# A change to a kernel

A Trainium2 kernel in Tile for eight cores. Each change is traced through the code before it is run; then its result is given, and at the end why.

## The inputs

From the reference program:

~~~python
kernel_name = 'mk_seq_postln_d1_jaxref_r8_12b81b'
~~~

The reference program's inputs, by name, type and shape, before any split over the cores:

~~~text
L0_attn_x: bfloat16 [16, 512, 128]
L0_attn_W1_q: bfloat16 [64, 256]
L0_attn_W2_q: bfloat16 [64, 256]
L0_attn_W1_k: bfloat16 [64, 128]
L0_attn_W2_k: bfloat16 [64, 128]
L0_attn_Wv: bfloat16 [128, 128]
L0_attn_bv: bfloat16 [128]
L0_attn_Wo: bfloat16 [128, 128]
L0_attn_bo: bfloat16 [128]
L0_ffn_Wg_s: bfloat16 [256, 128]
L0_ffn_Wu_s: bfloat16 [256, 128]
L0_ffn_Wd_s: bfloat16 [128, 256]
L0_ffn_Wg: bfloat16 [8, 256, 128]
L0_ffn_Wu: bfloat16 [8, 256, 128]
L0_ffn_Wd: bfloat16 [8, 128, 256]
L0_ffn_Wr: bfloat16 [8, 128]
L0_ffn_rb: bfloat16 [8]
~~~

## The kernel

This version passes the check below.

~~~python
import concourse.bass as bass
import concourse.tile as tile
from concourse import mybir
from concourse.masks import make_identity
BF = mybir.dt.bfloat16
F16 = mybir.dt.float16
F32 = mybir.dt.float32
ALU = mybir.AluOpType
ACT = mybir.ActivationFunctionType
AX = mybir.AxisListType
SCALE = 6.0 ** -0.5
def input_shard_spec():
    return {"L0_attn_x": (("core_a", "core_b", "hbm"), None, None)}
def view(ap, off, dims):
    return bass.AP(ap.tensor, ap.offset + off, [list(ap.ap[0])] + [list(d) for d in dims])
def kernel(tc, ins, outs):
    nc = tc.nc
    out = outs[0]
    x = ins["L0_attn_x"]
    V, S, G, PE = nc.vector, nc.scalar, nc.gpsimd, nc.tensor
    NB, T, D, H, E = 2, 512, 128, 16, 8
    with (
        tc.sbuf_pool(name="const", bufs=1) as cp,
        tc.sbuf_pool(name="work", bufs=2) as wp,
        tc.sbuf_pool(name="work1", bufs=1) as w1,
        tc.sbuf_pool(name="pp", bufs=2) as pp,
        tc.sbuf_pool(name="ffn", bufs=4) as fp,
        tc.psum_pool(name="ps", bufs=5) as ps,
        tc.psum_pool(name="po", bufs=1) as po,
        tc.psum_pool(name="pm", bufs=2) as pm,
    ):
        xT = cp.tile([128, NB, 16 + T], BF, name="xT")
        wq = cp.tile([128, 256], BF, name="wq")
        wk = cp.tile([128, 128], BF, name="wk")
        wvT = cp.tile([128, 128], BF, name="wvT")
        woT = cp.tile([128, 128], BF, name="woT")
        wgT = cp.tile([128, 9, 2, 128], BF, name="wgT")
        wuT = cp.tile([128, 9, 2, 128], BF, name="wuT")
        wdT = cp.tile([128, 2, 9, 128], BF, name="wdT")
        wrb = cp.tile([8, 128], BF, name="wrb")
        rb_b = cp.tile([128, E], BF, name="rb_b")
        bo_b = cp.tile([128, D], BF, name="bo_b")
        avg = cp.tile([128, 128], BF, name="avg")
        bv_c = cp.tile([128, 1], BF, name="bv_c")
        def tr(dst, src):
            nc.sync.dma_start_transpose(out=dst, in_=src)
        tr(xT[:, 0, 16:16 + T], x[0])
        S.dma_start(out=wq[0:64], in_=ins["L0_attn_W1_q"][:, :])
        nc.sync.dma_start(out=wk[0:64], in_=ins["L0_attn_W1_k"][:, :])
        S.dma_start(out=wq[64:128], in_=ins["L0_attn_W2_q"][:, :])
        nc.sync.dma_start(out=wk[64:128], in_=ins["L0_attn_W2_k"][:, :])
        tr(wvT[:], ins["L0_attn_Wv"][:, :])
        tr(xT[:, 1, 16:16 + T], x[1])
        tr(woT[:], ins["L0_attn_Wo"][:, :])
        for nm, dst in (("Wu", wuT), ("Wg", wgT)):
            tr(dst[:, 0].rearrange("p a i -> p (a i)"), ins["L0_ffn_%s_s" % nm][:, :])
            tr(dst[:, 1:9].rearrange("p e a i -> p (e a i)"), ins["L0_ffn_" + nm][:].rearrange("e h d -> (e h) d"))
        tr(wdT[:, :, 0], ins["L0_ffn_Wd_s"][:, :])
        tr(wdT[:, :, 1:9].rearrange("p a e i -> p a (e i)"), ins["L0_ffn_Wd"][:].rearrange("e i h -> (e i) h"))
        S.preload_act_table_set("natural_log_exp_and_others")
        idb = cp.tile([128, 128], BF, name="idb")
        idh = cp.tile([128, 128], F16, name="idh")
        make_identity(nc, idb[:])
        make_identity(nc, idh[:])
        idf = cp.tile([128, 128], F32, name="idf")
        ones = cp.tile([128, 1], BF, name="ones")
        G.memset(ones[:], 1.0)
        G.memset(avg[:], 1.0 / 128)
        I32 = mybir.dt.int32
        wrank = cp.tile([128, 4, E], I32, name="wrank")
        for e in range(E):
            G.memset(wrank[:, :, e], E - 1 - e)
        G.memset(xT[:, :, 0:16], 0.0)
        wqm = cp.tile([128, 2, 64], BF, name="wqm")
        wqp = cp.tile([128, 2, 64], BF, name="wqp")
        wkm = cp.tile([128, 2, 64], BF, name="wkm")
        pw = pm.tile([128, 3, 128], BF, name="w_ps", tag="m")
        PE.transpose(pw[:, 0], wq[:, 0:128], idb[:])
        PE.transpose(pw[:, 1], wq[:, 128:256], idb[:])
        PE.transpose(pw[:, 2], wk[:], idb[:])
        for w, dst in ((0, wqm), (1, wqp), (2, wkm)):
            for hf in range(2):
                (S.copy if w == 2 else V.tensor_copy)(
                    dst[:, hf].rearrange("p (k c h) -> p k c h", k=2, c=4),
                    pw[:, w].rearrange("p (k f h c) -> p k f c h", k=2, f=2, c=4)[:, :, hf])
        q_all = cp.tile([128, NB, 2, 4, 2, 128], F16, name="q_all")
        V.memset(q_all[:].bitcast(F32), 0.0)
        for b in range(NB):
            for hf in range(2):
                for w, v in ((0, -1.0), (1, 1.0)):
                    G.memset(q_all[:, b, hf, :, w, 0:64].rearrange("p i (h c) -> p i h c", c=8)[:, :, :, 6], v)
        hmask = cp.tile([128, 8], F32, name="hmask")
        G.memset(hmask[:], 1.0)
        G.affine_select(out=hmask[:], in_=hmask[:], pattern=[[-8, 8]], compare_op=ALU.is_ge, fill=0.0,
                        base=0, channel_multiplier=1)
        G.affine_select(out=hmask[:], in_=hmask[:], pattern=[[8, 8]], compare_op=ALU.is_ge, fill=0.0,
                        base=7, channel_multiplier=-1)
        G.dma_start(out=bv_c[:], in_=ins["L0_attn_bv"][:].rearrange("(p o) -> p o", o=1))
        G.dma_start(out=bo_b[:], in_=ins["L0_attn_bo"][:].partition_broadcast(128))
        G.dma_start(out=wrb[:], in_=ins["L0_ffn_Wr"][:, :])
        G.dma_start(out=rb_b[:], in_=ins["L0_ffn_rb"][:].partition_broadcast(128))
        vx = cp.tile([128, NB, H, 4, 9], F16, name="vx")
        G.memset(vx[:, :, :, :, 8], 1.0)
        qT = cp.tile([128, NB, 2, T], F16, name="qT")
        kms = cp.tile([128, 4, 8, T], F16, name="kms")
        for n in (1, 2, 3):
            G.memset(kms[:, n].bitcast(F32), 0.0)
        kM = {}
        n2_all = cp.tile([128, 4, 8, 8], F32, name="n2_all")
        rp_all = cp.tile([128, 4, 8, 8], F32, name="rp_all")
        flag = cp.tile([1, 1], mybir.dt.int32, name="flag")
        cws = cp.tile([128, NB, 4, E], F16, name="cws")
        xes = cp.tile([128, NB, E, T], F16, name="xes")
        o_sb = cp.tile([128, 4, NB, 2, 64], F16, name="o_sb")
        x2T = cp.tile([128, NB, T], F16, name="x2T")
        bv_f = cp.tile([128, 1], F32, name="bv_f")
        wrT = cp.tile([128, E], F32, name="wrT")
        def small_setup():
            V.tensor_copy(idf[:], idb[:])
            V.tensor_copy(bv_f[:], bv_c[:])
            pr = pm.tile([128, 1024], BF, name="m_ps", tag="m")
            PE.transpose(pr[:, 0:8], wrb[:], idb[0:8, 0:8])
            V.tensor_copy(wrT[:], pr[:, 0:8])
        def proj(dst, b, hf):
            for i in range(4):
                xi = xT[:, b, 16 + i * 128:16 + (i + 1) * 128]
                PE.matmul(dst[:, i, 0:64], lhsT=xi, rhs=wqm[:, hf], start=True, stop=False, skip_group_check=True)
                PE.matmul(dst[:, i, 0:64], lhsT=xT[:, b, 15 + i * 128:15 + (i + 1) * 128], rhs=wqp[:, hf],
                          start=False, stop=True, skip_group_check=True)
                PE.matmul(dst[:, i, 64:128], lhsT=xi, rhs=wkm[:, hf], start=True, stop=True, skip_group_check=True)
        def values(b):
            pj = pm.tile([128, 4, 128], F32, name="m_ps", tag="m")
            for i in range(4):
                PE.matmul(pj[:, i], lhsT=xT[:, b, 16 + i * 128:16 + (i + 1) * 128], rhs=wvT[:],
                          start=True, stop=True, skip_group_check=True)
            V.tensor_copy(vx[:, b, :, :, 0:8].rearrange("p h i d -> p i h d"), pj[:].rearrange("p i (h d) -> p i h d", d=8))
        def rsqrt(dst, v, n):
            h = wp.tile([128, n], mybir.dt.int32, name="nr_i%d" % n)
            t = wp.tile([128, n], F32, name="nr_t%d" % n)
            V.tensor_scalar(h[:], v.bitcast(mybir.dt.int32), 1, None, ALU.logical_shift_right)
            V.tensor_scalar(dst.bitcast(mybir.dt.int32), h[:], -1.0, float(0x5F3759DF), ALU.mult, ALU.add)
            for _ in range(2):
                V.tensor_tensor(t[:], dst, dst, ALU.mult)
                V.scalar_tensor_tensor(t[:], t[:], -0.5, v, ALU.mult, ALU.mult)
                V.scalar_tensor_tensor(dst, t[:], 1.5, dst, ALU.add, ALU.mult)
        def lines(b, hf):
            first = b == 0 and hf == 0
            pj = pm.tile([128, 4, 128], F32, name="m_ps", tag="m")[:]
            proj(pj, b, hf)
            t1 = w1.tile([128, 8, 6, 8], F32, name="t1", tag="ev%d" % max(0, 2 * b + hf - 1))
            t2 = wp.tile([128, 8, 6, 8], F32, name="t2")
            pr_sb = wp.tile([128, 4, 128], F32, name="pr_sb")
            (S.copy if b == 0 else V.tensor_copy)(pr_sb[:], pj)
            pr_ = pr_sb[:].rearrange("p i (w k c h) -> p (i w) k c h", w=2, k=2, c=4)
            idx = 0
            for i in range(3):
                n = 3 - i
                pi = pr_[:, :, 0, i:i + 1, :].broadcast_to([128, 8, n, 8])
                ri = pr_[:, :, 1, i:i + 1, :].broadcast_to([128, 8, n, 8])
                V.tensor_tensor(t1[:, :, idx:idx + n], pi, pr_[:, :, 1, i + 1:4, :], ALU.mult)
                V.tensor_tensor(t2[:, :, idx:idx + n], ri, pr_[:, :, 0, i + 1:4, :], ALU.mult)
                idx += n
            L = wp.tile([128, 8, 6, 8], F32, name="L")
            V.tensor_tensor(L[:], t1[:], t2[:], ALU.subtract)
            sq = wp.tile([128, 8, 6, 8], F32, name="sq")
            if first:
                S.square(sq[:], L[:])
            else:
                V.tensor_tensor(sq[:], L[:], L[:], ALU.mult)
            n2, rp = n2_all[:, 2 * b + hf], rp_all[:, 2 * b + hf]
            V.tensor_reduce(n2, sq[:].rearrange("p u c h -> p u h c"), AX.X, ALU.add)
            rm = wp.tile([128, 4, 8], F32, name="rm")
            if first:
                V.tensor_scalar(n2, n2, 1e-24, 65536.0, ALU.max, ALU.mult)
                S.activation(rp, n2, ACT.Ln)
                S.activation(rp, rp, ACT.Exp, scale=-0.5)
                V.tensor_scalar(rp, rp, 256.0, None, ALU.mult)
            else:
                V.tensor_scalar(n2, n2, 1e-24, None, ALU.max)
                rsqrt(rp.rearrange("p u h -> p (u h)"), n2.rearrange("p u h -> p (u h)"), 64)
            V.tensor_scalar(rm[:], rp.rearrange("p (i w) h -> p i w h", w=2)[:, :, 1], -1.0, None, ALU.mult)
            qv = q_all[:, b, hf, :, :, 0:64].rearrange("p i w (h c) -> p i w c h", c=8)
            Lv = L[:].rearrange("p (i w) c h -> p i w c h", w=2)
            rv = rp.rearrange("p (i w) h -> p i w h", w=2)
            V.tensor_tensor(qv[:, :, 0, 0:6], Lv[:, :, 0],
                            rv[:, :, 0].unsqueeze(2).broadcast_to([128, 4, 6, 8]), ALU.mult)
            for c0, st in ((0, 5), (2, 1), (1, 3)):
                rr = rm[:] if c0 == 1 else rv[:, :, 1]
                src = L[:].rearrange("p (i w) c h -> p i w c h", w=2)[:, :, 1, c0 + st::-st]
                V.tensor_tensor(qv[:, :, 1, 5 - c0 - st:6 - c0:st], src[:, :, 0:2],
                                rr.unsqueeze(2).broadcast_to([128, 4, 2, 8]), ALU.mult)
            if first:
                G.tensor_scalar(n2, n2, 1.0 / 65536.0, None, ALU.mult)
            yield
            km = kms[:, 2 * b + hf]
            kM[b, hf] = km
            pk = pm.tile([128, 512], F16, name="k_ps", tag="m")
            pq = pm.tile([128, 4, 128], F16, name="q_ps", tag="m")
            kT = wp.tile([128, 512], F16, name="kT")
            def ktr(i):
                PE.transpose(pk[:, i * 128:(i + 1) * 128], q_all[:, b, hf, i, 1], idh[:])
            ktr(0)
            for i in range(4) if first else ():
                PE.transpose(pq[:, i], q_all[:, b, hf, i, 0], idh[:])
            for i in range(1, 4):
                ktr(i)
            for i in () if first else range(4):
                PE.transpose(pq[:, i], q_all[:, b, hf, i, 0], idh[:])
            if first:
                S.copy(qT[:, b, hf], pq[:].rearrange("p i t -> p (i t)"))
                for c0, c1 in ((0, 128), (128, 512)):
                    V.tensor_copy(kT[:, c0:c1], pk[:, c0:c1])
                    for h in (0, 1):
                        V.tensor_scalar(km[:, h, c0:c1], kT[:, c0:c1], hmask[:, h:h + 1], None, ALU.mult)
                yield
                hs_ = (4, 5, 2, 3, 6, 7)
            else:
                with tc.high_priority(offset=1000):
                    V.tensor_copy(kT[:], pk[:])
                    for h in (4, 5, 2, 3, 6, 7) if b == 0 else (0, 1, 4, 5, 2, 3, 6, 7):
                        nc.sync.dma_start(out=km[8 * h:8 * h + 8, h], in_=kT[8 * h:8 * h + 8])
                    V.tensor_copy(qT[:, b, hf], pq[:].rearrange("p i t -> p (i t)"))
                    for h in (0, 1) if b == 0 else ():
                        V.tensor_scalar(km[:, h], kT[:], hmask[:, h:h + 1], None, ALU.mult)
                hs_ = ()
            for h in hs_:
                V.tensor_scalar(km[:, h], kT[:], hmask[:, h:h + 1], None, ALU.mult)
            yield
        last_exp = {}
        off = {0: 0, 1: 512, 3: 896, 2: 1024}
        units = [(b, gp, pr, k) for b in range(NB) for gp in range(2) for pr in range(2) for k in range(5)]
        banks, pts, oaccs = {}, {}, {}
        def emit_qk(n):
            b, gp, pr, k = units[n]
            def qk(dst, gi, hh, j):
                PE.matmul(dst, lhsT=kM[b, gp][:, gi * 4 + 2 * pr + hh, j * 128:(j + 1) * 128],
                          rhs=qT[:, b, gp, j * 128:T], start=True, stop=True, skip_group_check=True)
            st = [ps.tile([128, 512], F32, name="s_ps", tag="s") for _ in range(2)]
            for hh in range(2):
                if k == 4:
                    for gi in range(2):
                        qk(st[hh][:, 256 * gi:256 * gi + 256], gi, hh, 2)
                elif k % 2 == 0:
                    qk(st[hh][:], k // 2, hh, 0)
                else:
                    qk(st[hh][:, 0:384], k // 2, hh, 1)
                    qk(st[hh][:, 384:512], k // 2, hh, 3)
            banks[n] = st
        def emit_exp(n):
            b, gp, pr, k = units[n]
            if k == 0:
                pts[n // 5] = pp.tile([128, 2, 2, 1280], F16, name="p_t", tag="p%d" % pr)
            pt = pts[n // 5]
            st = banks.pop(n)
            for hh in range(2):
                if k == 4:
                    last_exp[b] = S.activation(pt[:, :, hh, 1024:1280], st[hh][:].rearrange("p (g c) -> p g c", g=2),
                                               ACT.Exp, scale=SCALE)
                else:
                    c = 512 * (k % 2)
                    S.activation(pt[:, k // 2, hh, c:c + 512], st[hh][:], ACT.Exp, scale=SCALE)
            if k == 4:
                blk, pat = pt[:, :, :, 1024:1152], [[0, 2], [0, 2], [1, 128]]
            elif k % 2 == 0:
                blk, pat = pt[:, k // 2, :, 0:128], [[0, 2], [1, 128]]
            else:
                blk = pt[:, k // 2, :, 512:1280].rearrange("p h (u c) -> p h u c", c=384)[:, :, :, 0:128]
                pat = [[0, 2], [0, 2], [1, 128]]
            G.affine_select(out=blk, in_=blk, pattern=pat, compare_op=ALU.is_ge,
                            fill=0.0, base=0, channel_multiplier=-1)
        def emit_av(grp, hd):
            b, gp, pr, _ = units[5 * grp]
            gi, hh = divmod(hd, 2)
            if pr == 0 and hd == 0:
                oaccs[b, gp] = po.tile([128, 4, 8 * 9], F32, name="o_acc", tag="o")
            oacc, pt = oaccs[b, gp], pts[grp]
            h8 = gi * 4 + 2 * pr + hh
            h = gp * 8 + h8
            for i in range(4):
                for j in range(i + 1):
                    o0 = off[j] + 128 * (i - j)
                    PE.matmul(oacc[:, i, h8 * 9:h8 * 9 + 9], lhsT=pt[:, gi, hh, o0:o0 + 128],
                              rhs=vx[:, b, h, j], start=(j == 0), stop=(j == i), skip_group_check=True)
            if pr == 1 and hd == 3:
                ov = oacc[:].rearrange("p i (h d) -> p i h d", d=9)
                rs = wp.tile([128, 4, 8], F32, name="rs")
                with tc.high_priority(offset=1000):
                    V.reciprocal(rs[:], ov[:, :, :, 8])
                    V.tensor_tensor(o_sb[:, :, b, gp].rearrange("p i (h d) -> p i h d", d=8),
                                    ov[:, :, :, 0:8], rs[:].unsqueeze(3).broadcast_to([128, 4, 8, 8]), ALU.mult)
        eps = cp.tile([128, 1], F32, name="eps")
        G.memset(eps[:], 1e-5)
        mhalf = cp.tile([128, 4], F32, name="mhalf")
        G.memset(mhalf[:], -0.5)
        def layernorm(src, dst, n, act=0, gap=0):
            st = wp.tile([128, n, 6], F32, name="st%d" % n)
            mv = wp.tile([128, n, 2], F32, name="mv%d" % n)
            for i in range(n):
                V.bn_stats(st[:, i], src[:, i])
            for i in range(n):
                V.bn_aggr(mv[:, i], st[:, i])
            rstd = wp.tile([128, n], F32, name="rstd%d" % n)
            if act:
                for _ in range(act):
                    yield
                S.activation(rstd[:], mv[:, :, 1], ACT.Ln, bias=eps[:, 0:1])
                S.activation(rstd[:], rstd[:], ACT.Exp, scale=-0.5)
            else:
                v = wp.tile([128, n], F32, name="var%d" % n)
                V.tensor_scalar(v[:], mv[:, :, 1], 1e-5, None, ALU.add)
                G.tensor_tensor(rstd[:], v[:], mhalf[:, 0:n], ALU.pow)
                for _ in range(gap):
                    yield
            for i in range(n):
                V.tensor_scalar(dst[:, i], src[:, i], mv[:, i, 0:1], rstd[:, i:i + 1], ALU.subtract, ALU.mult)
        def post_attn(b, W):
            late = b == 1
            pt = pm.tile([128, 1024], F16, name="m_ps", tag="m")
            for i in range(4):
                PE.transpose(pt[:, i * 128:(i + 1) * 128], o_sb[:, i, b].rearrange("p f d -> p (f d)"), idh[:])
            oT = wp.tile([128, T], F16, name="oT")
            V.tensor_scalar(oT[:], pt[:, 0:T], bv_f[:, 0:1], None, ALU.add)
            pa = pm.tile([128, 4, 128], F32, name="m_ps", tag="m")
            for i in range(4):
                PE.matmul(pa[:, i], lhsT=xT[:, b, 16 + i * 128:16 + (i + 1) * 128], rhs=idb[:], start=(i == 0), stop=False,
                          skip_group_check=True)
                PE.matmul(pa[:, i], lhsT=avg[:], rhs=bo_b[:], start=False, stop=False, skip_group_check=True)
            for _ in range(W[0]):
                yield
            for i in range(4):
                PE.matmul(pa[:, i], lhsT=oT[:, i * 128:(i + 1) * 128], rhs=woT[:], start=False, stop=True,
                          skip_group_check=True)
            x2 = w1.tile([128, 4, D], F32, name="x2")
            yield from layernorm(pa, x2, 4, W[1])
            for _ in range(W[2]):
                yield
            pt = pm.tile([128, 512], F32, name="m_ps", tag="m")
            for i in range(4):
                PE.transpose(pt[:, i * 128:(i + 1) * 128], x2[:, i], idf[:])
            x2Tf = w1.tile([128, T], F32, name="x2Tf")
            V.tensor_copy(x2Tf[:], pt[:])
            x2Tb = x2T[:, b]
            (S.copy if late else V.tensor_copy)(x2Tb.rearrange("p (i t) -> p t i", i=4),
                                                  pt[:].rearrange("p (t i) -> p t i", i=4))
            for _ in range(W[3]):
                yield
            pl = pm.tile([128, 4, E], F32, name="m_ps", tag="m")
            for i in range(4):
                PE.matmul(pl[:, i], lhsT=x2Tf[:, i * 128:(i + 1) * 128], rhs=wrT[:], start=True, stop=True,
                          skip_group_check=True)
            p = wp.tile([128, 4, E], F32, name="p")
            V.tensor_tensor(p[:], pl[:], rb_b[:].unsqueeze(1).broadcast_to([128, 4, E]), ALU.add)
            if not late:
                for _ in range(W[4]):
                    yield
                S.activation(p[:], p[:], ACT.Exp, scale=-1.0)
                V.tensor_scalar(p[:], p[:], 1.0, None, ALU.add)
                V.reciprocal(p[:], p[:])
            else:
                for _ in range(W[4]):
                    yield
                S.activation(p[:], p[:], ACT.Tanh, scale=0.5)
                V.tensor_scalar(p[:], p[:], 0.5, 0.5, ALU.mult, ALU.add)
            key = wp.tile([128, 4, E], F32, name="key")
            V.scalar_tensor_tensor(key[:].bitcast(I32), p[:].bitcast(I32), -8, wrank[:], ALU.bitwise_and, ALU.bitwise_or)
            top = wp.tile([128, 4, 8], F32, name="top")
            for i in range(4):
                V.max(top[:, i], key[:, i])
            sel = wp.tile([128, 4, E], F32, name="sel")
            V.tensor_tensor(sel[:], key[:], top[:, :, 1:2].broadcast_to([128, 4, E]), ALU.is_ge)
            cw = cws[:, b]
            V.tensor_tensor(cw, sel[:], p[:], ALU.mult)
            for _ in range(W[5]):
                yield
            for e in range(E):
                gate(b, e, late)
                if b == 0 or e % 2:
                    yield
        def gate(b, e, late=False):
            cw, xe, x2Tb = cws[:, b], xes[:, b], x2T[:, b]
            if isinstance(e, int):
                ce, xo = cw[:, :, e:e + 1], xe[:, e]
            else:
                ce, xo = cw[:, :, bass.ds(e, 1)], pick(xe, e)
            pb = pm.tile([128, 512], F32, name="m_ps", tag="m")
            for i in range(4):
                PE.matmul(pb[:, i * 128:(i + 1) * 128], lhsT=ce[:, i].to_broadcast([128, 128]),
                          rhs=idh[:], start=True, stop=True, skip_group_check=True)
            src = pb[:].rearrange("p (t i) -> p i t", i=4)
            xo = xo.rearrange("p (i t) -> p i t", i=4)
            xi = x2Tb.rearrange("p (i t) -> p i t", i=4)
            if late and e in (3, 5, 7):
                cb = fp.tile([128, 4, 128], F16, name="cb")
                S.copy(cb[:], src)
                G.tensor_tensor(xo, cb[:], xi, ALU.mult)
            else:
                V.tensor_tensor(xo, src, xi, ALU.mult)
        def gated(b, e):
            return x2T[:, b] if e == 0 else xes[:, b, e - 1]
        def part(b, half=None):
            subs = range(4) if half is None else range(2 * half, 2 * half + 2)
            pool, tag = (pm, "m") if half == 0 else (po, "o")
            pieces = [(e, (a,)) for e in range(9) for a in range(2)] if half is None else [(e, (0, 1)) for e in range(9)]
            pt = dict(b=b, subs=subs, last=b == 1 and half == 1, pool=pool, tag=tag, hs={})
            return [(pt, n, e, aa) for n, (e, aa) in enumerate(pieces)]
        def up(pt, n, e, aa, h=None):
            b, subs = pt["b"], pt["subs"]
            c0, c1 = 128 * subs[0], 128 * (subs[-1] + 1)
            xe = gated(b, e)
            g_ = ps.tile([128, len(aa), c1 - c0], F32, name="s_ps", tag="s")
            u_ = ps.tile([128, len(aa), c1 - c0], F32, name="s_ps", tag="s")
            for k, a in enumerate(aa):
                PE.matmul(g_[:, k], lhsT=wgT[:, e, a], rhs=x2T[:, b, c0:c1], start=True, stop=True, skip_group_check=True)
            for k, a in enumerate(aa):
                PE.matmul(u_[:, k], lhsT=wuT[:, e, a], rhs=xe[:, c0:c1], start=True, stop=True, skip_group_check=True)
            sg = fp.tile([128, len(aa), c1 - c0], BF, name="sg")
            S.activation(sg[:], g_[:], ACT.Silu)
            if h is None:
                h = fp.tile([128, len(aa), c1 - c0], BF, name="h")
            if n % 3 == 2 and not (pt["last"] and n > 6):
                us = fp.tile([128, len(aa), c1 - c0], BF, name="us")
                S.copy(us[:], u_[:])
                G.tensor_tensor(h[:], sg[:], us[:], ALU.mult)
            else:
                V.tensor_tensor(h[:], sg[:], u_[:], ALU.mult)
            pt["hs"][n] = h
        def down(pt, n, e, aa):
            b, subs = pt["b"], pt["subs"]
            if n == 0:
                pt["acc"] = pt["pool"].tile([128, len(subs), 128], F32, name="f_acc", tag=pt["tag"])
                for k, i in enumerate(subs):
                    PE.matmul(pt["acc"][:, k], lhsT=x2T[:, b, 128 * i:128 * i + 128], rhs=idh[:],
                              start=(k == 0), stop=False, skip_group_check=True)
            h = pt["hs"].pop(n)
            for ka, a in enumerate(aa):
                for k, i in enumerate(subs):
                    PE.matmul(pt["acc"][:, k], lhsT=h[:, ka, 128 * k:128 * k + 128], rhs=wdT[:, a, e],
                              start=False, stop=(e == 8 and a == 1), skip_group_check=True)
            if e == 8 and aa[-1] == 1:
                mine = cp.tile([128, len(subs), D], BF, name="mine%d_%d" % (b, subs[0]))
                if pt["last"]:
                    S.preload_act_table_set("natural_log_exp_and_others")
                yield from layernorm(pt["acc"], mine, len(subs), int(pt["last"]), 1)
                gather((b, subs, mine))
        def gather(done):
            b, subs, mine = done
            k = b * (1 + subs[0] // 2)
            every, recv = everys[k], cc.sems[k]
            inc = cc.remote_dma_broadcast_einops(every[:], mine[:].rearrange("p i d -> p (i d)"),
                                                 remote_sem=recv, repeat="R p f -> S p R f")
            cc.wait_inc(recv, inc, acquire=[every[:]])
            ov = out[:].rearrange("(r b) (p i) d -> b p r i d", b=2, p=128)[b]
            for r0 in range(0, 8, 4):
                nc.sync.dma_start(out=ov[:, r0:r0 + 4, subs[0]:subs[-1] + 1].rearrange("p r i d -> p r (i d)"),
                                  in_=every[:, r0:r0 + 4])
        def check():
            c2 = w1.tile([128, 4, 64], F32, name="c2")
            n2v, rpv = [t[:].rearrange("p r u h -> p r (u h)") for t in (n2_all, rp_all)]
            G.tensor_tensor(c2[:], rpv, rpv, ALU.mult)
            G.tensor_tensor(c2[:], c2[:], n2v, ALU.mult)
            for _ in range(3):
                yield
            chk = wp.tile([128, 4], F32, name="chk")
            V.tensor_reduce(chk[:], c2[:], AX.X, ALU.max)
            ok = wp.tile([128, 4], BF, name="ok")
            V.tensor_scalar(ok[:], chk[:], 2.0, None, ALU.is_le)
            for _ in range(2):
                yield
            pc = pm.tile([1, 4], F32, name="c_ps", tag="m")
            PE.matmul(pc[:], lhsT=ones[:], rhs=ok[:], start=True, stop=True)
            mn = wp.tile([1, 1], F32, name="mn")
            V.tensor_reduce(mn[:], pc[:], AX.X, ALU.min)
            V.tensor_scalar(flag[:], mn[:], 127.5, None, ALU.is_lt)
        def pick(ap, n):
            d = ["d%d" % k for k in range(len(ap.shape) - 2)]
            return ap[:, bass.ds(n, 1)].rearrange("p o %s -> p (o %s) %s" % (" ".join(d), d[0], " ".join(d[1:])))
        def true_max():
            neg = w1.tile([128, 128], F16, name="neg")
            G.memset(neg[:], 0.0)
            G.affine_select(out=neg[:], in_=neg[:], pattern=[[-1, 128]], compare_op=ALU.is_ge, fill=-60000.0,
                            base=0, channel_multiplier=1)
            km_, q_ = kms[:].rearrange("p r h t -> p (r h) t"), qT[:].rearrange("p b f t -> p (b f) t")
            v_ = vx[:].rearrange("p b h i d -> p (b h) i d")
            o_ = o_sb[:].rearrange("p i b f (h d) -> p i (b f h) d", d=8)
            with tc.For_i(0, 4, 1) as r, tc.For_i(0, 8, 1) as h:
                km, q, v = pick(km_, r * 8 + h), pick(q_, r), pick(v_, r * 8 + h)
                mx = wp.tile([128, 4], F32, name="mx")
                for i in range(4):
                    n = 128 * (i + 1)
                    pl = ps.tile([128, 512], F32, name="s_ps", tag="s")
                    PE.matmul(pl[:, 0:n], lhsT=q[:, n - 128:n], rhs=km[:, 0:n], start=True, stop=False,
                              skip_group_check=True)
                    PE.matmul(pl[:, n - 128:n], lhsT=idh[:], rhs=neg[:], start=False, stop=True, skip_group_check=True)
                    V.tensor_reduce(mx[:, i:i + 1], pl[:, 0:n], AX.X, ALU.max)
                fix = w1.tile([128, 4, 16, 8], F16, name="fix")
                V.memset(fix[:], 0.0)
                V.tensor_scalar(fix[:, :, bass.ds(h, 1), 6], mx[:].unsqueeze(2), -1.0, None, ALU.mult)
                pf = pm.tile([128, 512], F16, name="f_ps", tag="m")
                for i in range(4):
                    PE.transpose(pf[:, i * 128:(i + 1) * 128], fix[:, i].rearrange("p h c -> p (h c)"), idh[:])
                V.tensor_tensor(q, q, pf[:], ALU.add)
                st = [ps.tile([128, 512], F32, name="s_ps", tag="s") for _ in range(3)]
                p = w1.tile([128, 1280], F16, name="p1")
                for j, dst in ((0, st[0][:]), (1, st[1][:, 0:384]), (3, st[1][:, 384:512]), (2, st[2][:, 0:256])):
                    PE.matmul(dst, lhsT=km[:, j * 128:(j + 1) * 128], rhs=q[:, j * 128:T], start=True, stop=True,
                              skip_group_check=True)
                for k, n in ((0, 512), (1, 512), (2, 256)):
                    S.activation(p[:, 512 * k:512 * k + n], st[k][:, 0:n], ACT.Exp, scale=SCALE)
                for j in range(4):
                    G.affine_select(out=p[:, off[j]:off[j] + 128], in_=p[:, off[j]:off[j] + 128], pattern=[[1, 128]],
                                    compare_op=ALU.is_ge, fill=0.0, base=0, channel_multiplier=-1)
                oa = pm.tile([128, 4, 9], F32, name="oa_ps", tag="m")
                for i in range(4):
                    for j in range(i + 1):
                        o0 = off[j] + 128 * (i - j)
                        PE.matmul(oa[:, i], lhsT=p[:, o0:o0 + 128], rhs=v[:, j], start=(j == 0), stop=(j == i),
                                  skip_group_check=True)
                rs = wp.tile([128, 4], F32, name="rs1")
                V.reciprocal(rs[:], oa[:, :, 8])
                V.tensor_tensor(o_[:, :, bass.ds(r * 8 + h, 1)], oa[:, :, 0:8].unsqueeze(2),
                                rs[:].unsqueeze(2).unsqueeze(3).broadcast_to([128, 4, 1, 8]), ALU.mult)
            g = post_attn(0, (0, 0, 0, 0, 0, 1))
            next(g)
            with tc.For_i(0, E, 1) as e:
                gate(0, e)
            for n in range(3):
                up(*pieces[n], h=pieces[n][0]["hs"][n])
            PE.addr_align(256)
        def run(*gens):
            for g in gens:
                for _ in g:
                    pass
        def seq(*items):
            for it in items:
                if it is None:
                    yield
                elif not hasattr(it, "send"):
                    it()
                    yield
                else:
                    yield from it
        ET = mybir.EngineType
        with tc.manual_schedule(engines={ET.PE, ET.Activation}):
            l00, l01 = lines(0, 0), lines(0, 1)
            next(l00)
            next(l01)
            with tc.high_priority(offset=3000):
                next(l00)
            emit_qk(0)
            with tc.high_priority(offset=2000):
                run(l00)
            emit_qk(1)
            fills = {0: [seq(lambda: values(0))], 1: [seq(small_setup)], 6: [lines(1, 0)], 7: [l01], 14: [lines(1, 1)],
                     16: [seq(lambda: values(1))], 24: [seq(check())],
                     26: [post_attn(0, (1, 2, 1, 2, 1, 3))]}
            defer = {6: 15, 14: 25}
            active = []
            for n in range(40):
                emit_exp(n)
                if n // 5 == 4:
                    for hd in {1: (0, 1), 2: (2, 3)}.get(n % 5, ()):
                        emit_av(3, hd)
                elif n >= 5 and n % 5:
                    emit_av(n // 5 - 1, n % 5 - 1)
                for g in fills.get(n, []):
                    if n in defer:
                        next(g)
                        fills.setdefault(defer[n], []).append(g)
                    else:
                        active.append(g)
                active = [g for g in active if next(g, 0) is None]
                if n + 2 < 40:
                    emit_qk(n + 2)
            for hd in range(4):
                if hd == 0:
                    active = [g for g in active if next(g, 0) is None]
                emit_av(7, hd)
            pieces = part(0) + part(1, 0) + part(1, 1)
            for n in range(3):
                up(*pieces[n])
        bad = nc.values_load(flag[0:1, 0:1], min_val=0, max_val=1)
        with tc.If(bad):
            true_max()
        everys = [w1.tile([128, 8, n * D], BF, name="every%d" % k, tag="ev%d" % k) for k, n in enumerate((4, 2, 2))]
        with tc.collective(replica_groups=[list(range(8))], shared_outs=[e[:] for e in everys], sems=3) as cc:
            with tc.manual_schedule(engines={ET.PE, ET.Activation}):
                active = [post_attn(1, (1, 0, 9, 2, 1, 3))] + active
                ending = []
                with tc.high_priority(offset=1000):
                    next(active[0])
                for n in range(len(pieces)):
                    with tc.high_priority(offset=1000):
                        active = [g for g in active if next(g, 0) is None]
                    if n + 3 < len(pieces):
                        up(*pieces[n + 3])
                    with tc.high_priority(offset=1000):
                        ending = [g for g in ending if next(g, 0) is None]
                    g = down(*pieces[n])
                    if next(g, 0) is None:
                        ending.append(g)
                run(*ending)
~~~

## The check

Each version is built for the chip and then run in the instruction-level simulator with its race detector on. The run must end, and the outputs must be finite and agree with the reference within bounds. A version can fail by a data race, a semaphore race, a deadlock, NaN or inf, wrong values, a read of memory that it has not written, or a refusal by the build. The simulator fills memory that was never written with NaN and refuses most reads of bytes that still belong to an earlier tile. Tile gives a tile its slot at its first write; tiles of one tag take their slots in the order in which the code first writes them, while other ready work may be reordered; a deadlock over slots is found when the kernel is built.

## Change 1, to the kernel above

~~~diff
--- before.py
+++ after.py
@@ -19,6 +19,7 @@
     x = ins["L0_attn_x"]
     V, S, G, PE = nc.vector, nc.scalar, nc.gpsimd, nc.tensor
     NB, T, D, H, E = 2, 512, 128, 16, 8
+    AH = 1
     with (
         tc.sbuf_pool(name="const", bufs=1) as cp,
         tc.sbuf_pool(name="work", bufs=2) as wp,
@@ -331,7 +332,7 @@
                 PE.matmul(pa[:, i], lhsT=oT[:, i * 128:(i + 1) * 128], rhs=woT[:], start=False, stop=True,
                           skip_group_check=True)
             x2 = w1.tile([128, 4, D], F32, name="x2")
-            yield from layernorm(pa, x2, 4, W[1])
+            yield from layernorm(pa, x2, 4, W[1], int(late))
             for _ in range(W[2]):
                 yield
             pt = pm.tile([128, 512], F32, name="m_ps", tag="m")
@@ -403,22 +404,28 @@
             pieces = [(e, (a,)) for e in range(9) for a in range(2)] if half is None else [(e, (0, 1)) for e in range(9)]
             pt = dict(b=b, subs=subs, last=b == 1 and half == 1, pool=pool, tag=tag, hs={})
             return [(pt, n, e, aa) for n, (e, aa) in enumerate(pieces)]
-        def up(pt, n, e, aa, h=None):
+        def up(pt, n, e, aa):
+            up_mm(pt, n, e, aa)
+            up_h(pt, n, e, aa)
+        def up_mm(pt, n, e, aa):
             b, subs = pt["b"], pt["subs"]
             c0, c1 = 128 * subs[0], 128 * (subs[-1] + 1)
             xe = gated(b, e)
-            g_ = ps.tile([128, len(aa), c1 - c0], F32, name="s_ps", tag="s")
-            u_ = ps.tile([128, len(aa), c1 - c0], F32, name="s_ps", tag="s")
+            if n not in pt["hs"]:
+                pt["hs"][n] = [ps.tile([128, len(aa), c1 - c0], F32, name="s_ps", tag="s"),
+                               ps.tile([128, len(aa), c1 - c0], F32, name="s_ps", tag="s"),
+                               fp.tile([128, len(aa), c1 - c0], BF, name="sg")]
+            g_, u_, sg = pt["hs"][n]
             for k, a in enumerate(aa):
                 PE.matmul(g_[:, k], lhsT=wgT[:, e, a], rhs=x2T[:, b, c0:c1], start=True, stop=True, skip_group_check=True)
             for k, a in enumerate(aa):
                 PE.matmul(u_[:, k], lhsT=wuT[:, e, a], rhs=xe[:, c0:c1], start=True, stop=True, skip_group_check=True)
-            sg = fp.tile([128, len(aa), c1 - c0], BF, name="sg")
             S.activation(sg[:], g_[:], ACT.Silu)
-            if h is None:
-                h = fp.tile([128, len(aa), c1 - c0], BF, name="h")
+        def up_h(pt, n, e, aa):
+            g_, u_, sg = pt["hs"][n]
+            h = fp.tile(list(sg.shape), BF, name="h")
             if n % 3 == 2 and not (pt["last"] and n > 6):
-                us = fp.tile([128, len(aa), c1 - c0], BF, name="us")
+                us = fp.tile(list(sg.shape), BF, name="us")
                 S.copy(us[:], u_[:])
                 G.tensor_tensor(h[:], sg[:], us[:], ALU.mult)
             else:
@@ -484,10 +491,11 @@
             o_ = o_sb[:].rearrange("p i b f (h d) -> p i (b f h) d", d=8)
             with tc.For_i(0, 4, 1) as r, tc.For_i(0, 8, 1) as h:
                 km, q, v = pick(km_, r * 8 + h), pick(q_, r), pick(v_, r * 8 + h)
+                st = [ps.tile([128, 512], F32, name="s_ps", tag="s") for _ in range(3)]
                 mx = wp.tile([128, 4], F32, name="mx")
                 for i in range(4):
                     n = 128 * (i + 1)
-                    pl = ps.tile([128, 512], F32, name="s_ps", tag="s")
+                    pl = st[i % 3]
                     PE.matmul(pl[:, 0:n], lhsT=q[:, n - 128:n], rhs=km[:, 0:n], start=True, stop=False,
                               skip_group_check=True)
                     PE.matmul(pl[:, n - 128:n], lhsT=idh[:], rhs=neg[:], start=False, stop=True, skip_group_check=True)
@@ -499,7 +507,6 @@
                 for i in range(4):
                     PE.transpose(pf[:, i * 128:(i + 1) * 128], fix[:, i].rearrange("p h c -> p (h c)"), idh[:])
                 V.tensor_tensor(q, q, pf[:], ALU.add)
-                st = [ps.tile([128, 512], F32, name="s_ps", tag="s") for _ in range(3)]
                 p = w1.tile([128, 1280], F16, name="p1")
                 for j, dst in ((0, st[0][:]), (1, st[1][:, 0:384]), (3, st[1][:, 384:512]), (2, st[2][:, 0:256])):
                     PE.matmul(dst, lhsT=km[:, j * 128:(j + 1) * 128], rhs=q[:, j * 128:T], start=True, stop=True,
@@ -523,8 +530,8 @@
             next(g)
             with tc.For_i(0, E, 1) as e:
                 gate(0, e)
-            for n in range(3):
-                up(*pieces[n], h=pieces[n][0]["hs"][n])
+            for n in range(AH):
+                up_mm(*pieces[n])
             PE.addr_align(256)
         def run(*gens):
             for g in gens:
@@ -576,18 +583,22 @@
                     active = [g for g in active if next(g, 0) is None]
                 emit_av(7, hd)
             pieces = part(0) + part(1, 0) + part(1, 1)
-            for n in range(3):
-                up(*pieces[n])
+            for n in range(AH):
+                up_mm(*pieces[n])
         bad = nc.values_load(flag[0:1, 0:1], min_val=0, max_val=1)
         with tc.If(bad):
             true_max()
         everys = [w1.tile([128, 8, n * D], BF, name="every%d" % k, tag="ev%d" % k) for k, n in enumerate((4, 2, 2))]
         with tc.collective(replica_groups=[list(range(8))], shared_outs=[e[:] for e in everys], sems=3) as cc:
             with tc.manual_schedule(engines={ET.PE, ET.Activation}):
-                active = [post_attn(1, (1, 0, 9, 2, 1, 3))] + active
+                active = active + [post_attn(1, (1, 0, 6, 2, 1, 4))]
                 ending = []
                 with tc.high_priority(offset=1000):
-                    next(active[0])
+                    next(active[-1])
+                for n in range(AH):
+                    up_h(*pieces[n])
+                for n in range(AH, 3):
+                    up(*pieces[n])
                 for n in range(len(pieces)):
                     with tc.high_priority(offset=1000):
                         active = [g for g in active if next(g, 0) is None]
~~~

### Trace

1. The hunks in order.
   - `AH = 1` is a new Python constant.
   - post_attn passes `int(late)` as layernorm's `gap`, which adds one yield for batch 1.
   - `up` splits into `up_mm` (tag "s" PSUM pair, `sg`, Silu) and `up_h` (`h`, `us`). `pt["hs"][n]` first holds the list `[g_, u_, sg]`, then `h`.
   - true_max allocates `st` (three "s" tiles) early, and `pl` becomes `st[i % 3]`.
   - true_max redoes only `up_mm` for piece 0.
   - Before the If, only `up_mm(pieces[0])` runs.
   - After the If, post_attn(1) goes last in `active`, W becomes (1, 0, 6, 2, 1, 4), then `up_h(0)`, `up(1)` and `up(2)` run.

2. Names and shapes. `up_mm` stores the list, and `up_h` unpacks `g_, u_, sg = pt["hs"][n]`. The unchanged line `pt["hs"][n] = h` then replaces it, and `down` pops `h`. The test `if n not in pt["hs"]` uses the part's own `n` and `pt`, so piece 18 (n = 0 of part(1, 0)) meets an empty dictionary. `sg.shape` is [128, 1, 512] or [128, 2, 256], the old shape of `h` and `us`. The slot size is unchanged at 1 KiB per partition.

3. Can the If run out of "s" slots? Before it, every `s_ps` of emit_qk has been read by an exp: n = 39 pops the last pair. Piece 0 takes two slots, and both stay live because `up_h` reads `u_` after the If. Inside, `st` takes three: i = 0 first writes st[0], i = 1 st[1], i = 2 st[2]. The total is 2 + 3 = 5, equal to `bufs=5`. At i = 3, `pl` is st[0] again, a rewrite and not a fourth tile. The three are free by the end of the loop, and the final `up_mm` takes none since key 0 exists.

4. Reuse of st[0] within a trip. At i = 0 the matmul writes columns 0:128, and `V.tensor_reduce(mx[:, i:i + 1], pl[:, 0:n], ...)` reads them. At i = 3 the write covers 0:512 with `start=True`, then the `neg` matmul adds on 384:512. The PSUM page of the Trainium skill says a first matmul clears the bits of the whole bank in its quadrants and overwrites its own elements. The 384:512 add therefore lands on fresh bits. The WAR edge against the reduce is on one tile, which Tile tracks. Later st[1] takes 0:384 and 384:512, each a single start/stop matmul, so a cleared bit costs nothing. All columns read by Exp (512, 512, 256) are written in the same trip.

5. What if the branch is taken: are piece 0's operands stale? `up_mm(*pieces[0])` runs after `next(g)` has rewritten x2T[:, 0], and rewrites `g_`, `u_` and `sg` in place. Piece 0 is e = 0, where `gated` returns x2T. Pieces 1 and 2 now run wholly after the If, and piece 2 (e = 1) reads xes[0], written in either path. On the untaken path the pre-If `up_mm` has filled the same three tiles. Both paths end ScalarE's work with Silu. The one ScalarE need of `up_h(0)` is none: n = 0 gives `n % 3 == 0`, so `V.tensor_tensor(h, sg, u_)` runs with only one PSUM input, as VectorE requires.

6. Does the generator order starve tag "m" (two slots)? post_attn(0) starts at n = 26 and advances 14 times through n = 39 and once more at hd = 0, 15 in all. Its waits use 10, so gates 0 to 4 are done and 5, 6, 7 remain. After the If, `next(active[-1])` steps post_attn(1): its `pt` and `pa` take both slots, and it stops at W[0]. At loop n = 0, gate 5 runs first and needs a slot. `pt` is released by the `oT` tensor_scalar, whose inputs are earlier in program order. The `oT` matmuls into `pa` come after gate 5's matmuls on TensorE, but gate 5's matmuls need only cws, idh and that freed slot. No cycle forms. Gates 6 and 7 at n = 1 and 2 reuse the same spare slot while `pa` is held or freed.

7. The added gap. For b = 1, `act` is W[1] = 0, so the else branch runs: `v`, the GpSimd pow on SBUF operands, one yield, then the tensor_scalars reading `pa`. `mhalf[:, 0:4]` fits n = 4. The yield sits at n = 0, and `pa` is read out at n = 1. For b = 0, `int(late)` is 0 and `act` 2 applies; in true_max both are 0, so `next(g)` still first stops at W[5] = 1, after cws is written.

8. Is batch 1 ready for its first up? The yields are: W[0] before the loop, gap at n = 0, W[2] at n = 1 to 6, W[3] at 7 and 8, W[4] at 9, W[5] at 10 to 13. Gates 0 and 1 run at n = 14, 2 and 3 at 15, 4 and 5 at 16, 6 and 7 at 17. Piece 18 (e = 0) is upped at n = 15 and needs x2T[:, 1], copied at n = 7. Piece 19 at n = 16 needs gate 0; piece 26 (e = 8) at n = 23 needs gate 7. Every producer precedes its reader.

9. Accumulators and the later slots. part(1, 0) takes an "m" bank at `down` n = 18; the last gate's `pb` is at n = 17 and its reader precedes. part(0)'s "o" bank is read out after its one gap, at n = 18; part(1, 1) asks for it at n = 27. In tag "s" after the If, piece 0 holds two, piece 1 two, piece 2's `g_` the fifth. Piece 2's `u_` waits for `up_h(0)`'s VectorE multiply, which comes earlier and depends only on finished work. `h` reaches four live tiles at up(n + 3) before down(n), equal to `bufs=4`, and the next write waits on an earlier down.

10. Batch 0's later gates against use: xes[5] comes from gate 5 at n = 0, and its first reader is piece 12 + 0 (e = 6) at n = 9. Gate 7 is written at n = 2 and read by piece 16 at n = 13.

11. Weighing. No fault follows from the printed lines. The riskiest access is the PSUM pair `g_`, `u_` held across the If while true_max runs; it is closed by `pl = st[i % 3]`, which keeps demand at exactly five banks, and by the rerun of `up_mm` inside the branch. How the builder treats a PSUM tile kept over a conditional is the remaining uncertainty. The forecast is that the version should pass.

Verdict before the run: it passes the check (chance of passing: 86 in 100).

### Result

The version passed the check.

## Why change 1 passed

A near version deadlocked:

~~~text
concourse.bass_interp.DeadlockException: Deadlock detected!
Tile s_ps_1339 (needed by I-1314, BassTileLoopBlock from kernel.py::492) is waiting for a slot of tag 's' of pool 'ps' (bufs=5); only 4 of that tag's slots are held (by s_ps_1281, s_ps_1282, s_ps_1287, s_ps_1288), but this control-flow block can't start until as many are free as its body uses.
If the tiles on a line above must be live at the same time, raise bufs= for their tag or give some of them another tag.
Core 0, ins I-1394, InstMatmult from kernel.py::321 deadlocked waiting for instruction I-1392, InstTensorTensor from kernel.py::527 to complete in instruction I-1394
[cut]
~~~

From that version to this one:

~~~diff
--- before.py
+++ after.py
@@ -20,5 +20,5 @@
     V, S, G, PE = nc.vector, nc.scalar, nc.gpsimd, nc.tensor
     NB, T, D, H, E = 2, 512, 128, 16, 8
-    AH = 2
+    AH = 1
     with (
         tc.sbuf_pool(name="const", bufs=1) as cp,
@@ -492,8 +492,9 @@
             with tc.For_i(0, 4, 1) as r, tc.For_i(0, 8, 1) as h:
                 km, q, v = pick(km_, r * 8 + h), pick(q_, r), pick(v_, r * 8 + h)
+                st = [ps.tile([128, 512], F32, name="s_ps", tag="s") for _ in range(3)]
                 mx = wp.tile([128, 4], F32, name="mx")
                 for i in range(4):
                     n = 128 * (i + 1)
-                    pl = ps.tile([128, 512], F32, name="s_ps", tag="s")
+                    pl = st[i % 3]
                     PE.matmul(pl[:, 0:n], lhsT=q[:, n - 128:n], rhs=km[:, 0:n], start=True, stop=False,
                               skip_group_check=True)
@@ -507,5 +508,4 @@
                     PE.transpose(pf[:, i * 128:(i + 1) * 128], fix[:, i].rearrange("p h c -> p (h c)"), idh[:])
                 V.tensor_tensor(q, q, pf[:], ALU.add)
-                st = [ps.tile([128, 512], F32, name="s_ps", tag="s") for _ in range(3)]
                 p = w1.tile([128, 1280], F16, name="p1")
                 for j, dst in ((0, st[0][:]), (1, st[1][:, 0:384]), (3, st[1][:, 384:512]), (2, st[2][:, 0:256])):
@@ -592,8 +592,8 @@
         with tc.collective(replica_groups=[list(range(8))], shared_outs=[e[:] for e in everys], sems=3) as cc:
             with tc.manual_schedule(engines={ET.PE, ET.Activation}):
-                active = [post_attn(1, (1, 0, 8, 2, 1, 3))] + active
+                active = active + [post_attn(1, (1, 0, 6, 2, 1, 4))]
                 ending = []
                 with tc.high_priority(offset=1000):
-                    next(active[0])
+                    next(active[-1])
                 for n in range(AH):
                     up_h(*pieces[n])
~~~

The tightest place is tag `s` of pool `ps`, `bufs=5`, across `tc.If(bad)`. With `AH = 1`, `up_mm` on piece 0 holds `g_` and `u_` over the If: the arm writes both again, and `up_h` reads `u_` afterwards. That leaves three slots for the loop in `true_max`. Its body writes exactly three tiles of the tag, because `st` is made once and `pl = st[i % 3]` reuses it. The sum is 2 + 3 = 5.

The near version has `AH = 2`, so pieces 0 and 1 hold four tiles, which fits the four names in the message, and one slot is free. Its body makes four `pl` tiles and three `st` tiles of the tag, and the message shows that one free slot is too few for it. The message gives the deciding rule: the control-flow block "can't start until as many are free as its body uses". The four are freed only after the block, so nothing moves. The waiting matmul and the `InstTensorTensor` are likely the transposes of `o_sb` in `post_attn` and the `o_` write in the loop, both consequences.

With four held, three shared tiles would still need seven slots. `AH = 1` with the old seven allocations is not run, so the share of each hunk is not separated.

On a chip. No chip run of this version is shown, and a pass in the simulator leaves that open.

The trace in hindsight. The forecast was right. Step 3 decided it: two held plus three in the loop make five, and the near version's message confirms that this count matters.

Step 3 misstates one reason: "both stay live because `up_h` reads `u_`". `up_h` issues no read of `g_`; that tile stays live because the arm's `up_mm` writes and reads it again.

Step 9 is therefore false at "Piece 2's `u_` waits for `up_h(0)`'s VectorE multiply". The last access to piece 0's `g_` is its Silu, so after the If that slot is free: `u_` of piece 0 and two pairs make five.

The pass settles step 11's doubt over PSUM tiles kept across a conditional for this build.

To carry over. When a change keeps PSUM tiles live across a Tile conditional that holds a loop whose body does not use them, add the held tiles to the slots that the loop body needs of that tag and compare with `bufs`; as the message puts it, the control-flow block "can't start until as many are free as its body uses".
